# Prologue schedule: staggered loading of the four head groups' score operands, with some row-maximum work moved ahead of the score items

A Trainium2 kernel in raw Bass, reviewed for correctness before it was run.

## The reference

~~~python
import numpy as np
import jax
import jax.numpy as jnp
def _softmax(x, axis=-1):
    return jax.nn.softmax(x, axis=axis)
def _gelu(x):
    return jax.nn.gelu(x, approximate=True)
def _silu(x):
    return jax.nn.silu(x)
def _sigmoid(x):
    return jax.nn.sigmoid(x)
def _layernorm(x, axis=-1, eps=1e-05):
    m = jnp.mean(x, axis=axis, keepdims=True)
    v = jnp.var(x, axis=axis, keepdims=True)
    return (x - m) / jnp.sqrt(v + eps)
def _scatter_add(tgt, idx, src, axis=0):
    return tgt.at[idx].add(src)
def _segment_sum(src, seg, n):
    return jax.ops.segment_sum(src, seg, n)
kernel_name = 'mk_seq_postln_d1_jaxref_r8_39df27'
def setup_inputs(seed: int=0):
    np.random.seed(seed)
    _w = jnp.asarray
    def _L0_attn_setup():
        import jax, jax.numpy as jnp
        import numpy as np
        D_MODEL = 128
        NUM_HEADS = 16
        D_K = D_MODEL // NUM_HEADS
        ROPE_THETA = 10000.0
        def _apply_rope(t):
            S, dk = (t.shape[-2], t.shape[-1])
            inv_freq = 1.0 / ROPE_THETA ** (jnp.arange(0, dk, 2) / dk)
            angles = jnp.outer(jnp.arange(S), inv_freq)
            cos = jnp.repeat(jnp.cos(angles), 2, axis=-1).astype(t.dtype)
            sin = jnp.repeat(jnp.sin(angles), 2, axis=-1).astype(t.dtype)
            t_even = t[..., 0::2]
            t_odd = t[..., 1::2]
            t_rot = jnp.stack([-t_odd, t_even], axis=-1).reshape(t.shape)
            return t * cos + t_rot * sin
        key = jax.random.key(seed)
        kx, kq, kk, kv, ko = jax.random.split(key, 5)
        B, S = (4, 256)
        std = (2.0 / (D_MODEL + D_MODEL)) ** 0.5
        def w(k):
            return jax.random.truncated_normal(k, -3.0, 3.0, (D_MODEL, D_MODEL), jnp.float32) * std
        return {'x': jax.random.normal(kx, (B, S, D_MODEL), jnp.float32), 'Wq': w(kq), 'Wk': w(kk), 'Wv': w(kv), 'Wo': w(ko)}
    _L0_attn_in = _L0_attn_setup()
    def _L0_ffn_setup():
        import jax, jax.numpy as jnp
        import numpy as np
        B, S, H, E, F = (2, 256, 128, 8, 512)
        key = jax.random.key(seed)
        k1, k2, k3, k4 = jax.random.split(key, 4)
        h = jax.random.normal(k1, (B, S, H), dtype=jnp.float32)
        Wr = jax.random.normal(k2, (H, E), dtype=jnp.float32) / np.sqrt(H)
        W1 = jax.random.normal(k3, (E, H, F), dtype=jnp.float32) / np.sqrt(H)
        W2 = jax.random.normal(k4, (E, F, H), dtype=jnp.float32) / np.sqrt(F)
        return {'h': h, 'Wr': Wr, 'W1': W1, 'W2': W2}
    _L0_ffn_in = _L0_ffn_setup()
    _d = {'L0_attn_x': _L0_attn_in['x'], 'L0_attn_Wq': _L0_attn_in['Wq'], 'L0_attn_Wk': _L0_attn_in['Wk'], 'L0_attn_Wv': _L0_attn_in['Wv'], 'L0_attn_Wo': _L0_attn_in['Wo'], 'L0_ffn_Wr': _L0_ffn_in['Wr'], 'L0_ffn_W1': _L0_ffn_in['W1'], 'L0_ffn_W2': _L0_ffn_in['W2']}
    _x0 = _d['L0_attn_x']
    _d['L0_attn_x'] = jax.random.normal(jax.random.fold_in(jax.random.key(seed), 1), (4, 1024, 128), dtype=_x0.dtype)
    del _x0
    return _d
def reference(L0_attn_x, L0_attn_Wq, L0_attn_Wk, L0_attn_Wv, L0_attn_Wo, L0_ffn_Wr, L0_ffn_W1, L0_ffn_W2):
    def _L0_attn_ref(x, Wq, Wk, Wv, Wo):
        import jax, jax.numpy as jnp
        import numpy as np
        D_MODEL = 128
        NUM_HEADS = 16
        D_K = D_MODEL // NUM_HEADS
        ROPE_THETA = 10000.0
        def _apply_rope(t):
            S, dk = (t.shape[-2], t.shape[-1])
            inv_freq = 1.0 / ROPE_THETA ** (jnp.arange(0, dk, 2) / dk)
            angles = jnp.outer(jnp.arange(S), inv_freq)
            cos = jnp.repeat(jnp.cos(angles), 2, axis=-1).astype(t.dtype)
            sin = jnp.repeat(jnp.sin(angles), 2, axis=-1).astype(t.dtype)
            t_even = t[..., 0::2]
            t_odd = t[..., 1::2]
            t_rot = jnp.stack([-t_odd, t_even], axis=-1).reshape(t.shape)
            return t * cos + t_rot * sin
        B, S, D = x.shape
        H, dk = (NUM_HEADS, D_K)
        q = jnp.einsum('bsi,io->bso', x, Wq).reshape(B, S, H, dk).swapaxes(1, 2)
        k = jnp.einsum('bsi,io->bso', x, Wk).reshape(B, S, H, dk).swapaxes(1, 2)
        v = jnp.einsum('bsi,io->bso', x, Wv).reshape(B, S, H, dk).swapaxes(1, 2)
        q = _apply_rope(q)
        k = _apply_rope(k)
        scores = jnp.einsum('bhqd,bhkd->bhqk', q, k) / dk ** 0.5
        causal = jnp.tril(jnp.ones((S, S), dtype=bool))
        scores = jnp.where(causal, scores, -jnp.inf)
        attn = jax.nn.softmax(scores, axis=-1)
        out = jnp.einsum('bhqk,bhkd->bhqd', attn, v)
        out = out.swapaxes(1, 2).reshape(B, S, D)
        return jnp.einsum('bsi,io->bso', out, Wo)
    def _L0_ffn_ref(h, Wr, W1, W2):
        import jax, jax.numpy as jnp
        import numpy as np
        B, S, H, E, F = (2, 256, 128, 8, 512)
        g = jax.nn.softmax(h @ Wr, axis=-1)
        top2_w, top2_idx = jax.lax.top_k(g, 2)
        top2_w = top2_w / jnp.sum(top2_w, axis=-1, keepdims=True)
        hid = jax.nn.relu(jnp.einsum('bsh,ehf->bsef', h, W1))
        expert_out = jnp.einsum('bsef,efh->bseh', hid, W2)
        top2_out = jnp.take_along_axis(expert_out, top2_idx[..., None], axis=2)
        return jnp.sum(top2_out * top2_w[..., None], axis=2)
    x = L0_attn_x
    x = _layernorm(x + _L0_attn_ref(x, L0_attn_Wq, L0_attn_Wk, L0_attn_Wv, L0_attn_Wo), axis=-1)
    x = _layernorm(x + _L0_ffn_ref(x, L0_ffn_Wr, L0_ffn_W1, L0_ffn_W2), axis=-1)
    return x
_drawn_inputs = setup_inputs
def setup_inputs(seed=0):
    import zlib
    import numpy as np
    out = dict(_drawn_inputs(seed))
    spreads = {}
    factors = {}
    for name, (base, spread) in spreads.items():
        noise = np.random.default_rng([zlib.crc32(name.encode()), seed]).standard_normal(out[name].shape)
        drawn = base * np.exp(spread * noise) if base else spread * noise
        out[name] = jnp.asarray(drawn.astype(out[name].dtype))
    for name, factor in factors.items():
        out[name] = (out[name] * factor).astype(out[name].dtype)
    return out
~~~

## The kernel before

This version passed the check below.

Parts that the change does not touch are left out, as marked.

~~~python
from contextlib import ExitStack
import numpy as np
import concourse.bass as bass
from concourse import mybir
F32 = mybir.dt.float32
BF16 = mybir.dt.bfloat16
U32 = mybir.dt.uint32
ALU = mybir.AluOpType
ACT = mybir.ActivationFunctionType
AX = mybir.AxisListType
P = 128
D = 128
H = 16
DK = D // H
G = 4
NG = H // G
NEG = -3.0e38
EPS = 1e-5
SHIFT_AT = 96
SLOTS = 3
RING = 4
def score_items():
    out = []
    for half in range(2):
        for j in range(4 * half + 4):
            w = 512 - max(0, P * j - 512 * half)
            out += [(half, j, (0, 1, 2, 3))] if w <= 256 else [(half, j, (0, 1)), (half, j, (2, 3))]
    return out
def max_items():
    out = []
    for i in range(8):
        if i < 2:
            out.append((0, i, (0, 1, 2, 3)))
        elif i < 4:
            out += [(0, i, (0, 1)), (0, i, (2, 3))]
        else:
            out += [(1, i, (h,)) for h in range(G)]
    return out
E_ITEMS = score_items()
M_ITEMS = max_items()
NE, NM = len(E_ITEMS), len(M_ITEMS)
M_HALF = sum(1 for m in M_ITEMS if m[0] == 0)
E_HALF = sum(1 for e in E_ITEMS if e[0] == 0)
DIAGONAL = [j >= 4 * half for half, j, _ in E_ITEMS]
PV_GROUPS = sorted({(half, j) for half, j, _ in E_ITEMS})
PV_LAST = [max(n for n, e in enumerate(E_ITEMS) if e[:2] == g) for g in PV_GROUPS]
GROUP_OF = [PV_GROUPS.index(e[:2]) for e in E_ITEMS]
NPV = len(PV_GROUPS)
IN_SLOT = ("E", "M", "MT", "N", "P", "AT", "O", "XT", "LG", "CT", "D")
M_FIXED = 120
LN_STEPS, CHOICE_STEPS, RANK_STEPS = 6, 23, 16
def maxima_of(db, g):
    return [(db, g, m) for m in range(NM)]
def frame(db, g, maxima, extra, start=0, stop=NE, late=0):
    e_work = [0 if e < start + late else (512 - max(0, P * j - 512 * half)) * len(heads)
              for e, (half, j, heads) in enumerate(E_ITEMS[:stop])]
    m_work = [P * (M_ITEMS[m][1] + 1) * len(M_ITEMS[m][2]) + M_FIXED for _, _, m in maxima]
    steps, n = [], 0
    for e in range(start, stop):
        share = sum(e_work[start:e + 1]) / sum(e_work[start:])
        while n < len(maxima) and sum(m_work[:n + 1]) <= share * sum(m_work) + 1:
            steps += maximum(*maxima[n])
            n += 1
        steps.append(("E", db, g, e))
        steps += extra.get(e, [])
    return steps
def maximum(db, g, m):
    return [("M", db, g, m)] + ([("MT", db, g, int(m + 1 == NM))] if m + 1 in (M_HALF, NM) else [])
def output_steps(db, g, first):
    before = {} if first else {2: [("C", *unit_before(db, g), 1)], 4: [("N", *unit_before(db, g), 1)]}
    return {8: [("C", db, g, 0)], 10: [("N", db, g, 0)], **before}
def unit_before(db, g):
    return (db, g - 1) if g else (db - 1, NG - 1)
def merge(*plans):
    out = {}
    for plan in plans:
        for e, steps in plan.items():
            out[e] = out.get(e, []) + steps
    return out
def projection_plan():
    p = lambda *ms: [("P", 1, 0, m) for m in ms]
    split = lambda which, i: [("G", 1, which, i)]
    return {0: p(0), 1: p(1), 2: p(2), 4: split(0, 0), 5: p(3) + split(0, 1), 6: split(0, 2), 7: p(4) + split(0, 3),
            8: split(0, 4) + [("SQ", 1, 0, 0)], 9: split(1, 0), 10: split(1, 1), 11: split(1, 2) + p(5),
            12: split(1, 3), 13: split(1, 4) + [("SQ", 1, 0, 1), ("SK", 1, 0, 0)]}
def ending(db):
    one = lambda kind, m=0: (kind, db, 0, m)
    ln = [one("L", i) for i in range(LN_STEPS)]
    choice = [one("R", i) for i in range(CHOICE_STEPS)]
    rank = [one("K", i) for i in range(RANK_STEPS)]
    scatter = [one("S", t) for t in range(8)]
    frame0 = {5: [one("AT")], 7: [one("O")], 8: ln[0:3], 11: ln[3:5], 13: ln[5:6], 14: [one("XT")], 15: [one("LG")]}
    frame0 = merge(frame0, {16 + i: choice[4 * i:4 * i + 4] for i in range(4)})
    frame1 = {0: choice[16:20], 1: choice[20:23], 2: [one("CT")], 18: [one("F")]}
    frame1 = merge(frame1, {3 + i: rank[3 * i:3 * i + 3] for i in range(6)}, {9 + t: [scatter[t]] for t in range(8)})
    return frame0, frame1
def laid(*units):
    return [("V", 1, g, 0) for g in units]
def numbered(steps):
    out, n = [], 0
    steps = steps + [("D", 0, 0, i) for i in range(-sum(x[0] in IN_SLOT for x in steps) % SLOTS)]
    for step in steps:
        out.append((*step, n))
        n += step[0] in IN_SLOT
    return out, n
def units_2_3(last):
    if last:
        return frame(0, 2, maxima_of(0, 3), output_steps(0, 2, False)) + frame(0, 3, [], output_steps(0, 3, False))
    return (frame(0, 2, maxima_of(0, 3), merge(output_steps(0, 2, False), projection_plan()))
            + frame(0, 3, maxima_of(1, 0), merge(output_steps(0, 3, False), {
                0: [("SK", 1, 1, 0)], 6: laid(0), 7: laid(1), 8: laid(2), 10: [("SK", 1, 2, 0)]}), late=3))
def units_0_1():
    end0, end1 = ending(0)
    own = {6: [("SK", 1, 3, 0)], 8: laid(3)}
    return (frame(1, 0, maxima_of(1, 1), merge(output_steps(1, 0, False), end0, own))
            + frame(1, 1, maxima_of(1, 2), merge(output_steps(1, 1, False), end1)))
def steps_before():
    steps = [("P", 1, 0, m) for m in range(3)] + [("G", 1, 0, i) for i in range(5)] + [("SQ", 1, 0, 0)]
    steps += [("P", 1, 0, 3), ("P", 1, 0, 4)] + [("G", 1, 1, i) for i in range(5)] + [("SQ", 1, 0, 1)]
    steps += [("SK", 1, g, 0) for g in range(NG)] + [("P", 1, 0, 5)] + laid(*range(NG))
    for item in maxima_of(1, 0)[:M_HALF]:
        steps += maximum(*item)
    extra = output_steps(1, 0, True)
    steps += frame(1, 0, maxima_of(1, 0)[M_HALF:], extra, stop=E_HALF)
    steps += frame(1, 0, maxima_of(1, 1), extra, start=E_HALF)
    steps += frame(1, 1, maxima_of(1, 2), output_steps(1, 1, False))
    return numbered(steps)
def steps_of_batch(last):
    if not last:
        return numbered([("X", 1, 0, 0)] + units_2_3(False) + units_0_1())
    one = lambda kind, m=0: (kind, 0, 0, m)
    end = [("C", 0, NG - 1, 1), ("N", 0, NG - 1, 1), one("AT"), one("O")] + [one("L", i) for i in range(LN_STEPS)]
    end += [one("XT"), one("LG")] + [one("R", i) for i in range(CHOICE_STEPS)] + [one("CT")]
    end += [one("K", i) for i in range(RANK_STEPS)] + [one("S", t) for t in range(8)]
    return numbered(units_2_3(True) + end)
def build(nc, x, Wq, Wk, Wv, Wo, Wr, W1, W2, cos, sin, out):
    B, S, _ = x.shape
    E, _, F = W1.shape
    NT = S // P
    FC = F // P
    T = B * NT
    NTILES = 2 * T + E
    REGION = (T + 1) * P
    RT, RT_CNT = CHOICE_STEPS + RANK_STEPS, 17
    SCALE = float(DK) ** -0.5
    assert S == 1024 and D == P and F == 512 and E == 8
    before, n_before = steps_before()
    body, n_body = steps_of_batch(False)
    tail, _ = steps_of_batch(True)
    assert n_before % SLOTS == 0 and n_body % SLOTS == 0
    ctx = ExitStack()
    with ctx:
        def sb(name, shape, dt=F32):
            return ctx.enter_context(nc.sbuf_tensor(name, shape, dt))
        def sem(name):
            return ctx.enter_context(nc.semaphore(name))
        slot = [ctx.enter_context(nc.psum_tensor(f"slot{i}", [P, 2, 512], F32)) for i in range(SLOTS)]
        opsum = [ctx.enter_context(nc.psum_tensor(f"opsum{i}", [P, 512], F32)) for i in range(2)]
        ident = sb("ident", [P, P])
        identb = sb("identb", [P, P], BF16)
        maskb = sb("maskb", [P, P], BF16)
        before_b = sb("before_b", [P, P], BF16)
        onesb = sb("onesb", [P, P], BF16)
        neg_half = sb("neg_half", [P, NT])
        zeros = sb("zeros", [P, D])
        counts = sb("counts", [P, NTILES], mybir.dt.int32)
        first_rows = sb("first_rows", [P, E])
        rev = sb("rev", [P, E])
        tile_no = sb("tile_no", [P, NTILES])
        xall = sb("xall", [P, T, D])
        w1s = sb("w1s", [P, E, F])
        wr = sb("wr", [P, E])
        chosen = sb("chosen", [P, 2, T, E])
        gates = sb("gates", [P, 2, T])
        row_f = sb("row_f", [P, 2, T])
        y_row = sb("y_row", [P, 2, T], U32)
        run = sb("run", [P, NT + 1, E])
        stat = sb("stat", [P, 4, NT])
        tinfo = sb("tinfo", [P, 3, NTILES], mybir.dt.int32)
        x_rows = nc.dram_tensor("x_rows", ((E + 1) * REGION, D), F32).ap()
        y_rows = nc.dram_tensor("y_rows", (NTILES * P, D), F32).ap()
        attention = ctx.enter_context(ExitStack())
        def sb(name, shape, dt=F32):
            return attention.enter_context(nc.sbuf_tensor(name, shape, dt))
        wq, wk, wv, wo = (sb(n, [P, D]) for n in ("wq", "wk", "wv", "wo"))
        wqr, wkr = sb("wqr", [P, D]), sb("wkr", [P, D])
        cosT, sinT = sb("cosT", [P, S]), sb("sinT", [P, S])
        xT = sb("xT", [P, S])
        tcos, tsin = sb("tcos", [P, S]), sb("tsin", [P, S])
        rope = sb("rope", [P, S])
        rest = sb("rest", [P, S])
        parts = sb("parts", [P, 2, 3, S], BF16)
        vraw = sb("vraw", [P, NT, D])
        vaug = [sb(f"vaug{g}", [P, NT, G, 32]) for g in range(NG)]
        stq = [sb(f"stq{g}", [P, 2, G, 512], BF16) for g in range(NG)]
        stk = [sb(f"stk{g}", [P, G, S], BF16) for g in range(NG)]
        negm = sb("negm", [P, 2, 2, 16])
        mrow = sb("mrow", [16, 2, P])
        mrest = sb("mrest", [16, 2, P])
        mparts = sb("mparts", [16, 2, 3, P], BF16)
        probs = [sb(f"probs{i}", [P, 2, 512]) for i in range(RING)]
        osb = sb("osb", [P, 2, 512])
        rsum = sb("rsum", [P, 2, 4, G])
        attn = sb("attn", [P, NT, D])
        attnT = tcos
        res = rest[:, :].rearrange("p (t d) -> p t d", t=NT)
        sq = rope[:, :].rearrange("p (t d) -> p t d", t=NT)
        rt = [sb(f"rt{i}", [P, NT, E]) for i in range(5)]
        cntb = sb("cntb", [P, NT, E], BF16)
        before_it = sb("before_it", [P, 2, NT, E])
        rs = sb("rs", [P, 4, NT])
        tbl = sb("tbl", [P, 8, NTILES])
        x1 = sb("x1", [P, NT, D])
        xr = sb("xr", [P, 2, NT], U32)
        xnext = sb("xnext", [P, NT, D])
        q_dram = nc.dram_tensor("q_dram", (B, H, 3, DK, S), BF16).ap()
        k_dram = nc.dram_tensor("k_dram", (B, H, 5, DK, S), BF16).ap()
        x_in = sem("x_in")
        x_rest_in = sem("x_rest_in")
        ident_done = sem("ident_done")
        keys_zeroed = sem("keys_zeroed")
        zeroed = [sem(f"zeroed{g}") for g in range(NG)]
        w_in = sem("w_in")
        consts = sem("consts")
        wrot = sem("wrot")
        filled = [sem(f"filled{i}") for i in range(SLOTS)]
        left = [sem(f"left{i}") for i in range(SLOTS)]
        vaug_done = sem("vaug_done")
        split_chain = sem("split_chain")
        parts_out = sem("parts_out")
        stack_in = [sem(f"stack_in{g}") for g in range(NG)]
        mparts_done = sem("mparts_done")
        mrow_in = [sem(f"mrow_in{i}") for i in range(2)]
        masked = sem("masked")
        pv_done = sem("pv_done")
        osb_done = sem("osb_done")
        dve_chain = sem("dve_chain")
        dve_recip = sem("dve_recip")
        max_chain = sem("max_chain")
        pool_settled = sem("pool_settled")
        dve_settled = sem("dve_settled")
        xnow_done = sem("xnow_done")
        xnext_done = sem("xnext_done")
        ln_sq = sem("ln_sq")
        ln_var = sem("ln_var")
        ln_pow = sem("ln_pow")
        x1_kept = sem("x1_kept")
        x1_free = sem("x1_free")
        run_zero = sem("run_zero")
        x1_done = sem("x1_done")
        wr_in = sem("wr_in")
        we_in = sem("we_in")
        spare_in = sem("spare_in")
        rt_chain = sem("rt_chain")
        rt_exp = sem("rt_exp")
        rows_done = sem("rows_done")
        scattered = sem("scattered")
        table_done = sem("table_done")
        out_done = sem("out_done")
        N_CONSTS = 13 + 2 * NG
        phase = ctx.enter_context(ExitStack())
        block = phase.enter_context(nc.Block())
        def sections(eng, do):
            do(-1, before)
            with eng.Fori(0, B - 1) as b:
                do(b, body)
            do(B - 1, tail)
        def slot_of(b, n):
            if isinstance(b, int) and b < 0:
                return n % SLOTS, n // SLOTS
            return n % SLOTS, n_before // SLOTS + n // SLOTS + b * (n_body // SLOTS)
        def taken(eng, b, steps, kind, db, g, m):
            n = next(x[4] for x in steps if x[:4] == (kind, db, g, m))
            s, used = slot_of(b, n)
            eng.wait_ge(left[s], used + 1)
        def place(heads, h, w):
            return h % 2, (h // 2) * w if len(heads) == G else 0
        def width(half, j):
            return 512 - max(0, P * j - 512 * half)
        def tokens(b):
            return slice(NT * b, NT * b + NT) if isinstance(b, int) else bass.ds(b * NT, NT)
        def bc(s_):
            return s_.unsqueeze(2).to_broadcast([P, s_.shape[1], D])
        def norm_squares(pool, k, y, sq):
            pool.wait_ge(dve_chain, 4 * k + 3)
            nc.gpsimd.tensor_tensor(sq, y, y, ALU.mult).then_inc(ln_sq, 1)
        def norm_power(pool, k):
            pool.wait_ge(ln_var, k + 1)
            nc.gpsimd.tensor_tensor(stat[:, 3, :], stat[:, 0, :], neg_half[:, :], ALU.pow).then_inc(ln_pow, 1)
        def layer_norm(dve, k, y, sq, m):
            v = nc.vector
            if 1 <= m <= 2:
                dve.wait_ge(dve_chain, 4 * k + m)
            if m == 0:
                v.tensor_reduce(stat[:, 0, :], y, AX.X, ALU.add).then_inc(dve_chain, 1)
            elif m == 1:
                v.tensor_scalar(stat[:, 1, :], stat[:, 0, :], 1.0 / D, None, ALU.mult).then_inc(dve_chain, 1)
            elif m == 2:
                v.tensor_tensor(y, y, bc(stat[:, 1, :]), ALU.subtract).then_inc(dve_chain, 1)
            elif m == 3:
                dve.wait_ge(ln_sq, k + 1)
                v.tensor_reduce(stat[:, 2, :], sq, AX.X, ALU.add).then_inc(dve_chain, 1)
            elif m == 4:
                dve.wait_ge(dve_chain, 4 * k + 4)
                v.tensor_scalar(stat[:, 0, :], stat[:, 2, :], 1.0 / D, EPS, ALU.mult, ALU.add).then_inc(ln_var, 1)
            else:
                dve.wait_ge(ln_pow, k + 1)
        def split_step(eng, ops, bb, which, m):
            if m:
                eng.wait_ge(split_chain, 5 * (2 * bb + which) + m)
            if m == 0:
                ops.tensor_tensor(rope[:, :], tcos[:, :], tsin[:, :], ALU.add).then_inc(split_chain, 1)
            elif m == 2:
                ops.tensor_tensor(rest[:, :], rope[:, :], parts[:, which, 0, :], ALU.subtract).then_inc(split_chain, 1)
            else:
                ops.tensor_tensor(parts[:, which, 2, :], rest[:, :], parts[:, which, 1, :], ALU.subtract
                                  ).then_inc(split_chain, 1)
        @block.sync
        def _(sp):
            xv = x.rearrange("b (t p) d -> p (b t) d", p=P)
            sp.dma_start(xall[:, 0:NT, :], xv[:, 0:NT, :]).then_inc(x_in, 16)
            for dst, src in ((wq, Wq), (wk, Wk), (wv, Wv), (wo, Wo), (cosT, cos), (sinT, sin)):
                sp.dma_start(dst[:, :], src).then_inc(w_in, 16)
            sp.dma_start(xall[:, NT:, :], xv[:, NT:, :]).then_inc(x_rest_in, 16)
            sp.dma_start(wr[:, :], Wr).then_inc(wr_in, 16)
# ... lines 326 to 351 left out
            def section(b, steps):
                for kind, db, g, m, n in steps:
                    if kind == "SQ":
                        store_parts(b + db, m)
                    if kind == "SK":
                        if steps is before:
                            sp.wait_ge(zeroed[g], 2)
                        else:
                            sp.wait_ge(pv_done, 1 + NPV * (NG * b + g + 1))
                        load_stack(b + db, g)
                    if kind == "MT":
                        shift_rows(NG * (b + db) + g, g, m)
            sections(sp, section)
        @block.tensor
        def _(pe):
# ... lines 367 to 369 left out
            def pv_group(b, steps, db, g, n):
                half, j = PV_GROUPS[n]
                u = NG * (b + db) + g
                taken(pe, b, steps, "E", db, g, PV_LAST[n])
                if DIAGONAL[PV_LAST[n]]:
# ... lines 375 to 387 left out
            def fill(b, steps, kind, db, g, m, n):
# ... lines 389 to 431 left out
                elif kind == "MT":
                    taken(pe, b, steps, "M", db, g, NM - 1 if m else M_HALF - 1)
                    mm = nc.tensor.transpose(ps[0:16, 0, 0:P], negm[:, g % 2, m, :], ident[:, :])
                elif kind == "E":
                    half, j, heads = E_ITEMS[m]
                    if m in (0, E_HALF):
                        pe.wait_ge(mrow_in[half], 48 * (NG * (b + db) + g + 1))
                    w = width(half, j)
                    for h in heads:
# ... lines 441 to 444 left out
                elif kind == "N":
                    pe.wait_ge(osb_done, 2 + 2 * (NG * (b + db) + g) + m + 1)
                    for t in range(4):
                        mm = nc.tensor.transpose(ps[:, 0, P * t:P * t + P], osb[:, m, P * t:P * t + P], ident[:, :])
                elif kind == "AT":
                    taken(pe, b, steps, "N", 0, NG - 1, 1)
                    for t in range(NT):
                        mm = nc.tensor.transpose(at(t), attn[:, t, :], ident[:, :])
# ... lines 453 to 462 left out
                elif kind == "CT":
                    pe.wait_ge(rt_chain, RT * b + RT_CNT)
                    for c, w in enumerate((before_b, onesb)):
                        mm = nc.tensor.matmul(ps[:, 0, NT * E * c:NT * E * (c + 1)], w[:, :],
                                              cntb[:, :, :].rearrange("p t e -> p (t e)"), start=True, stop=True,
# ... lines 468 to 477 left out
            def section(b, steps):
                waiting = []
                for kind, db, g, m, n in steps:
# ... lines 481 to 485 left out
                    if kind == "E":
                        while waiting:
                            wdb, wg, group = waiting[0]
                            item = PV_LAST[group]
                            if NE * (NG * (db - wdb) + g - wg) + m - item < 2 + DIAGONAL[item]:
                                break
                            pv_group(b, steps, *waiting.pop(0))
# ... lines 493 to 500 left out
        def _(act):
            act.sem_inc(osb_done, 2)
            def section(b, steps):
                for kind, db, g, m, n in steps:
# ... lines 505 to 509 left out
                    if kind == "P" and m == 5:
                        act.wait_ge(filled[s], used + 1)
                        if steps is not before:
                            act.wait_ge(vaug_done, NG * (b + 1))
                        nc.scalar.activation(vraw[:, :, :].rearrange("p a c -> p (a c)"), flat,
                                             ACT.Copy).then_inc(left[s], 1)
                    if kind == "E":
                        half, j, heads = E_ITEMS[m]
                        if not (steps is before and g == 0 and m < RING):
                            e = m - RING
                            act.wait_ge(pv_done, 2 + NPV * (NG * (b + db) + g + e // NE) + GROUP_OF[e % NE])
                        act.wait_ge(filled[s], used + 1)
                        wide = width(half, j) * len(heads) // 2
                        nc.scalar.activation(probs[m % RING][:, :, 0:wide], slot[s][:, :, 0:wide], ACT.Exp,
                                             scale=SCALE).then_inc(left[s], 1)
                    if kind == "C":
                        act.wait_ge(pv_done, 1 + NPV * (NG * (b + db) + g) + (NPV if m else 4))
                        nc.scalar.activation(osb[:, m, :], opsum[m][:, :], ACT.Copy).then_inc(osb_done, 1)
                    if kind == "G" and m in (1, 3):
# ... lines 529 to 539 left out
        def _(dve):
            two_ones = float(np.array([0x3F803F80], np.uint32).view(np.float32)[0])
            keys = [stk[g][:, :, :].rearrange("p h k -> p (h k)").bitcast(F32) for g in range(NG)]
            def stack_keys(g):
                nc.vector.memset(keys[g], 0.0).then_inc(keys_zeroed, 1)
# ... lines 545 to 553 left out
            def section(b, steps):
                for kind, db, g, m, n in steps:
# ... lines 556 to 567 left out
                    if kind == "SQ" and steps is before and m == 1:
                        for unit in range(1, NG):
                            stack_keys(unit)
                    if kind == "G" and m % 2 == 0 and steps is before:
# ... lines 572 to 591 left out
                    if kind == "MT":
                        dve.wait_ge(filled[s], used + 1)
                        if not (steps is before and g == 0):
                            dve.wait_ge(mparts_done, 2 * (NG * (b + db) + g - 1) + m + 1)
                        nc.vector.tensor_copy(mrow[:, m, :], ps[0:16, 0, 0:P]).then_inc(left[s], 1)
                    if kind == "N":
                        u = NG * (b + db) + g
                        dve.wait_ge(filled[s], used + 1)
                        view = ps[:, 0, :].rearrange("p (t h c) -> p t h c", t=4, h=G)
# ... lines 601 to 763 left out
        def _(pool):
# ... lines 765 to 767 left out
            nc.gpsimd.affine_select(out=ident[:, :], in_=ident[:, :], compare_op=ALU.not_equal, fill=1.0, base=0,
                                    pattern=[[-1, P]], channel_multiplier=1).then_inc(ident_done, 1)
            for g in range(NG):
                nc.gpsimd.memset(stq[g][:, :, :, :].rearrange("p a h q -> p (a h q)").bitcast(F32), 0.0
                                 ).then_inc(zeroed[g], 1)
# ... lines 773 to 792 left out
            nc.gpsimd.memset(tinfo[:, :, :], 0).then_inc(consts, 1)
            for g in range(NG):
                nc.gpsimd.memset(vaug[g][:, :, :, :], 0.0).then_inc(consts, 1)
            pool.wait_ge(consts, 13 + NG)
            for g in range(NG):
                nc.gpsimd.memset(vaug[g][:, :, :, DK:DK + 1], 1.0).then_inc(consts, 1)
            pool.wait_ge(consts, N_CONSTS)
# ... lines 800 to 818 left out
            def section(b, steps):
                for kind, db, g, m, n in steps:
# ... lines 821 to 825 left out
                    if kind == "V":
                        if (steps is before or steps is body) and g == 0:
                            taken(pool, b, steps, "P", 1, 0, 5)
                        if steps is not before:
                            pool.wait_ge(pv_done, 1 + NPV * (NG * b + g + 1))
                        lay_v(g)
                    if kind == "MT":
                        taken(pool, b, steps, "MT", db, g, m)
                        split_max(NG * (b + db) + g, steps is before and g == 0, m)
                    if kind == "E" and DIAGONAL[m]:
                        half, j, heads = E_ITEMS[m]
# ... lines 837 to 866 left out
        def sb(name, shape, dt=F32):
            return experts.enter_context(nc.sbuf_tensor(name, shape, dt))
        w2s = sb("w2s", [P, E, FC, D])
        LAG = 6
# ... lines 871 to 1032 left out
def rope_tables(S):
    inv = (1.0 / 10000.0 ** (np.arange(0, DK, 2, dtype=np.float32) / np.float32(DK))).astype(np.float32)
    angles = np.outer(np.arange(S, dtype=np.float32), inv).astype(np.float32)
    lay = lambda t: np.ascontiguousarray(np.tile(np.repeat(t.astype(np.float32), 2, axis=-1).T, (H, 1)))
    return lay(np.cos(angles)), lay(np.sin(angles))
_INS = ["L0_attn_x", "L0_attn_Wq", "L0_attn_Wk", "L0_attn_Wv", "L0_attn_Wo", "L0_ffn_Wr", "L0_ffn_W1", "L0_ffn_W2"]
def kernel(**inputs):
# ... lines 1040 to 1042 left out
    B, S, _ = inputs["L0_attn_x"].shape
# ... lines 1044 to 1046 left out
    for name, a in given.items():
        arrays[f"in_{name}_dram"] = a
        args.append(nc.dram_tensor(f"in_{name}_dram", a.shape, mybir.dt.from_np(a.dtype), kind="ExternalInput").ap())
    out = nc.dram_tensor("out_0_dram", (B, S, D), F32, kind="ExternalOutput").ap()
# ... lines 1051 to 1054 left out
~~~

## The change

The prologue for the first batch used to issue the operand loads of all four head groups before any row maximum started. The new schedule loads only group 0 first and spreads the loads of groups 1, 2 and 3 behind the row-maximum work. That keeps group 0's half-0 shift-row DMAs from queueing behind loads not yet needed. `LEAD = 4` extra maxima go ahead of each half's first score item, so TensorE has work while the shift rows travel through VectorE, GpSimd and DMA.

~~~diff
--- before.py
+++ after.py
@@ -46,8 +46,9 @@
 PV_LAST = [max(n for n, e in enumerate(E_ITEMS) if e[:2] == g) for g in PV_GROUPS]
 GROUP_OF = [PV_GROUPS.index(e[:2]) for e in E_ITEMS]
 NPV = len(PV_GROUPS)
 IN_SLOT = ("E", "M", "MT", "N", "P", "AT", "O", "XT", "LG", "CT", "D")
+LEAD = 4
 M_FIXED = 120
 LN_STEPS, CHOICE_STEPS, RANK_STEPS = 6, 23, 16
 def maxima_of(db, g):
     return [(db, g, m) for m in range(NM)]
@@ -116,14 +117,19 @@
             + frame(1, 1, maxima_of(1, 2), merge(output_steps(1, 1, False), end1)))
 def steps_before():
     steps = [("P", 1, 0, m) for m in range(3)] + [("G", 1, 0, i) for i in range(5)] + [("SQ", 1, 0, 0)]
     steps += [("P", 1, 0, 3), ("P", 1, 0, 4)] + [("G", 1, 1, i) for i in range(5)] + [("SQ", 1, 0, 1)]
-    steps += [("SK", 1, g, 0) for g in range(NG)] + [("P", 1, 0, 5)] + laid(*range(NG))
-    for item in maxima_of(1, 0)[:M_HALF]:
+    steps += [("SK", 1, 0, 0), ("P", 1, 0, 5)] + laid(*range(NG))
+    for n, item in enumerate(maxima_of(1, 0)[:M_HALF + LEAD]):
         steps += maximum(*item)
+        if n == M_HALF:
+            steps += [("SK", 1, 1, 0)]
     extra = output_steps(1, 0, True)
-    steps += frame(1, 0, maxima_of(1, 0)[M_HALF:], extra, stop=E_HALF)
-    steps += frame(1, 0, maxima_of(1, 1), extra, start=E_HALF)
+    steps += frame(1, 0, maxima_of(1, 0)[M_HALF + LEAD:], extra, stop=E_HALF)
+    for item in maxima_of(1, 1)[:LEAD]:
+        steps += maximum(*item)
+    steps += [("SK", 1, 2, 0), ("SK", 1, 3, 0)]
+    steps += frame(1, 0, maxima_of(1, 1)[LEAD:], extra, start=E_HALF)
     steps += frame(1, 1, maxima_of(1, 2), output_steps(1, 1, False))
     return numbered(steps)
 def steps_of_batch(last):
     if not last:
~~~

## The check

The check is the build for the chip, then a run in the instruction-level simulator with its race detector on. The run must end, and the outputs must be finite and agree with the reference within bounds. The ways it can end:

A. it passes
B. a data race: two accesses to the same memory (SBUF, PSUM or DRAM) that nothing orders, a PSUM bank conflict among them
C. a semaphore race: a wait that different increments can meet, or an increment or clear that is not ordered with a wait and can change what the wait sees
D. deadlock or hang: instructions wait on each other for ever, whether the build finds the cycle, the simulator stops, or the run times out
E. NaN or inf turns up in an output or on the way
F. wrong values: finite, but they differ from the reference by more than the check allows
G. a read of memory that was never written or still holds another tile's data, or an access out of bounds
H. the build refuses the kernel: no space, an operand or instruction that the hardware rules do not allow, or a check of the builder such as low-precision accumulation
I. the chip stops the program with an error

## The review, before the run

The change edits only `steps_before()`, the list that every engine walks in order. The main questions are whether any consumer now precedes its producer, and whether slot numbers or semaphore totals move.

**Item counts.** `M_ITEMS` gives `M_HALF` = 6 and `NM` = 22. `E_ITEMS` gives `E_HALF` = 6 and `NE` = 20.
- Unit 0 emits M0–M9 in the new loop and M10–M21 in the first frame. Unit 1 emits M0–M3 in the second loop and M4–M21 in the second frame. Nothing is dropped or repeated.
- `maximum` still puts MT 0 after M5 and MT 1 after M21. `frame` reaches a share of 1 at its last item, so unit 0's MT 1 still precedes E5.
- `SK` is not in `IN_SLOT`, so the number of slot steps, the padding and `n_before` are unchanged. The assert and the later `slot_of` arithmetic hold.

**Operand loads (`stq`, `stk`).**
- SP waits `sp.wait_ge(zeroed[g], 2)` before each load, as before. The clears come from GpSimd's early memsets and from VectorE's `stack_keys` for units 1–3 at SQ 1. Both lie ahead of every moved SK.
- SK 1 follows unit 0's M6 and precedes unit 1's M0 by a whole frame. SK 2 and SK 3 precede E6, while unit 2's maxima first appear in `frame(1, 1, maxima_of(1, 2), ...)`. Unit 3's maxima belong to the body. Each `stack_in[g]` still has its increment ahead of its first use.
- Each SK also precedes its own group's MT on SP. The shift-row writes therefore stay behind the wait on the clears.

**Deadlock.** This deserves the most attention, because SP now blocks on MT 0 before it issues SK 1.
- SP at MT 0 needs GpSimd's split, then VectorE's copy, then TensorE's transpose, then M0–M5, then group 0's load. SK 0 has already been issued, so nothing in the chain needs groups 1–3.
- PE at E0 waits `mrow_in[half]` at 48 and at E6 waits the other half at 48. Both MT steps come earlier in the list.
- Four M items and SK 2 and SK 3 now stand between E5 and E6, with M4 also falling there. Unit 1's M2 reuses E5's slot. E5 on ScalarE needs the PV group of item 1, which PE pops at E4 because 4−1 = 3.
- E6 needs the group ending at item 3, popped at E6 itself. E8 needs item 4, popped at E7. The pop rule counts E items only, so extra M items do not change the E item at which a group is popped.

**`negm`, `mrow`, `mparts`.**
- Units 0 and 1 use different `g % 2` planes of `negm`, so unit 1's earlier maxima do not touch unit 0's values.
- The MT order is still unit 0 half 0, unit 0 half 1, unit 1 half 0. The `mparts_done` count of `2 * (NG * (b + db) + g - 1) + m + 1` therefore keeps its meaning.

**PSUM slots and semaphore races.** `left[s]` and `filled[s]` alternate once per use, whichever engine drains the slot. `taken` looks the step number up in the new list, so a permutation keeps fills and drains serialized.

**Outputs.** C and N still sit at E8 and E10 of the second frame. All half-0 PV groups have been popped by E8, so `pv_done` reaches ScalarE's wait.

**DRAM.** Every SK remains after both SQ steps on SP, so a `parts_out` wait in `load_stack` sees the same totals.

**Numerics and limits.** Operands, shapes and arithmetic are the same. No buffer grows and no instruction form is new.

**Least trusted place.** The TensorE wait on `stack_in[g]` lies in an omitted part of `fill`. If it waited for all four groups at unit 0's first maximum, SP would be stuck at MT 0 and the kernel would hang. One semaphore per group makes a per-group wait by far the likelier form. An omitted branch keyed to the SK position is the other residual risk.

Chances: A 0.89, B 0.03, C 0.01, D 0.04, E 0.005, F 0.01, G 0.005, H 0.005, I 0.005.

Forecast: A

## The result

The version passed the check.

## Which parts matter

Each of these was run through the same check:

- the change without its part at lines 120 to 125 (from `steps += [("SK", 1, g, 0) for g in range(NG)] + [("P", 1, 0, 5)] + lai`) of the kernel before: passed the check

## Why

The change reorders one list, which every engine's `section` walks. It holds because no consumer moves ahead of its producer in that list, and no count in the printed lines depends on where an SK stands.

**Operand loads.** SP's order in the changed stretch is SK 0, MT 0 of unit 0, SK 1, MT 1 of unit 0, SK 2, SK 3, MT 0 of unit 1. M items do nothing on SP, so placing SK 1 after M6 puts it directly behind the MT 0 step.
- Unit 1's first maximum comes after E5, and unit 2's only in `frame(1, 1, maxima_of(1, 2), ...)`, so each load is listed before its first use.
- `sp.wait_ge(zeroed[g], 2)` still stands in front of every load. The VectorE clears of units 1 to 3 are at SQ 1, ahead of every SK.
- The slip to fear is SK 1 after unit 1's MT 0. SP would wait there for split maxima while unit 1's maxima lacked their operands, and with the waits inferred below the kernel would hang (not run).

**Maxima.**
- Unit 0 gets M0–M9, then M10–M21. Unit 1 gets M0–M3, then M4–M21. The slices `[:M_HALF + LEAD]` and `[M_HALF + LEAD:]` meet exactly, as do `[:LEAD]` and `[LEAD:]`.
- With the second slice left at `[M_HALF:]`, M6–M9 would appear twice. The padding in `numbered` would keep the assert on `n_before` content (not run).
- The order inside each unit is unchanged, so counts by position keep their meaning.

**Shift rows.** From the weights in `frame`, M20, M21 and MT 1 of unit 0 fall between E4 and E5. PE's `pe.wait_ge(mrow_in[half], 48 * (NG * (b + db) + g + 1))` at E6 therefore has its producer earlier in every list. Unit 1's MT 0 falls between E6 and E7, so its increments cannot meet unit 0's wait for 48 on half 0 at E0.

**Slots.** Around the half boundary the slot items run M21, MT 1, E5, then unit 1's M0, M1, M2, M3, M4, then E6.
- M2 takes E5's slot.
- ScalarE's E5 needs PV group 0, which ends at item 1. PE pops it at E4, since 4 − 1 = 3.
- E6 needs group 1, which ends at item 3 and is popped at E6.
- Extra M items do not change the E item at which a group is popped, because the rule counts E items; the pop at E6 now stands behind five M items, none of which needs it.
- SK takes no slot and no M item is added or lost, so `n_before` and `slot_of` stay the same.

**`negm`.** Units 0 and 1 use different `g % 2` planes, so unit 1's early maxima do not overwrite unit 0's. Had the lead belonged to a unit of the same parity, it would have needed a closer look.

**What the runs settle.** The kernel before passed, and so did the changed one. The run without lines 120 to 125 drops the whole schedule edit and keeps only an unused `LEAD = 4`, so it is the kernel before in all but name. It does not separate the moved loads from the advanced maxima. The waits inside `load_stack`, `shift_rows` and the M branch of `fill` are not printed, so their form is inferred from the passing run. No timing is shown.

## On a chip

A simulator pass does not show whether the later loads and advanced maxima shorten the prologue on the chip; nothing shown measures that. The Trainium skill's page on DMA bandwidth and descriptors says two DMAs issued on one queue are not ordered in their writes, so group 0's operand load and its shift rows must rest on semaphores or on disjoint bytes, and the lines that would show which are left out.

## The review in hindsight

The forecast of A was right. The deciding step was the deadlock trace: "SP at MT 0 needs GpSimd's split, then VectorE's copy, then TensorE's transpose, then M0–M5, then group 0's load. SK 0 has already been issued, so nothing in the chain needs groups 1–3." The PV pops counted at E4, E6 and E7 cover the M items added between E5 and E6. The review did not trace SP at MT 1 of unit 0, which now stands ahead of SK 2 and SK 3; in the list, no item of groups 1–3 that fills a slot comes before that step, so it does not need their loads either.

The doubt about `stack_in[g]` was fair, because that wait lies in lines left out, and the pass removes the fear of a wait on all four groups.

One loose point is in the stated intent, that `LEAD = 4` extra maxima go ahead of each half's first score item. Under `frame`'s weights the old list already put M6–M9 between MT 0 and E0, and the new one puts M6–M11 there, a net gain of two. Between E5 and E6 the count rises from one to five. The review counted the second place correctly and did not compare the first with the old list. Nothing in the forecast hung on it.

## What to carry to other kernels

When loads are moved later in a list that several engines walk, write out the issuing engine's own order. Check that each load precedes both its first consumer and any step of that engine which waits on work needing the load. When a loop's items are split between an explicit lead and a weighted frame, check that the slices meet exactly, and recount which items share a slot around the new boundary. A run that removes the whole edit only repeats the old version and isolates none of its parts.
